# A change to a kernel

A Trainium2 kernel in raw Bass. Each change is traced through the code before it is run; then its result is given, and at the end why.

## The inputs

The reference program's inputs, by name, type and shape:

~~~text
L0_attn_x: float32 [16, 512, 128]
L0_attn_W_in: float32 [128, 512]
L0_attn_b_in: float32 [512]
L0_attn_conv_w: float32 [256, 1, 4]
L0_attn_conv_b: float32 [256]
L0_attn_W_x: float32 [256, 32]
L0_attn_b_x: float32 [32]
L0_attn_W_dt: float32 [256, 256]
L0_attn_b_dt: float32 [256]
L0_attn_A_log: float32 [256, 16]
L0_attn_D: float32 [256]
L0_attn_W_out: float32 [256, 128]
L0_attn_b_out: float32 [128]
L0_ffn_router_w: float32 [8, 128]
L0_ffn_w1: float32 [8, 128, 512]
L0_ffn_b1: float32 [8, 512]
L0_ffn_w2: float32 [8, 512, 128]
L0_ffn_b2: float32 [8, 128]
L1_attn_w_kv: float32 [128, 256]
L1_attn_w_q: float32 [64, 128]
L1_attn_b_q: float32 [64]
L1_attn_w_out: float32 [128, 128]
L1_attn_b_out: float32 [128]
L1_ffn_w_gate: int32 [384, 128]
L1_ffn_w_up: int32 [384, 128]
L1_ffn_w_down: int32 [128, 384]
~~~

## The kernel

This version passes the check below. Parts that the changes do not touch are left out, as marked.

~~~python
import concourse.bass as bass
from concourse import mybir
from contextlib import ExitStack
class Steps:
    def __init__(self, sem, names):
        self.sem, self.names, self.per = sem, list(names), len(names)
    def upto(self, group, name):
        return group * self.per + self.names.index(name) + 1
class Group:
    def __init__(self, off, reg=None, stride=2):
        self.off, self.reg, self.stride, self.par = off, reg, stride, off % 2
    def __add__(self, k):
        return Group(self.off + k, self.reg, self.stride)
    def __sub__(self, k):
        return self + -k
    def __mul__(self, k):
        return k * self.off if self.reg is None else self.reg * (self.stride * k) + k * self.off
    __rmul__ = __mul__
    def __floordiv__(self, k):
        return Group(self.off // k, self.reg, self.stride // k)
    def least(self, k):
        return self.off >= k
def prog(nc, P):
    fp32 = mybir.dt.float32
# ... lines 25 to 31 left out
    B, L, D = x.shape
    DI = P["L0_attn_W_dt"].shape[0]
    NH = DI // 128
    N = 16
    TOK = B * L
    TILES = TOK // 128
    E, FF = P["L0_ffn_b1"].shape
# ... lines 39 to 41 left out
    SEQ = 2
    G = B // SEQ
    GT = SEQ * L
    KT = GT // 128
    TAPS = 4
    PAD = TAPS - 1
    HG = P["w_gateT"].shape[1]
    KH, KF = HG // 128, FF // 128
# ... lines 50 to 54 left out
    TB = L // 128
    BQ = 4
    ctx = ExitStack()
    with ctx:
        here = [ctx]
        def sb(n, s, d=fp32):
            return here[0].enter_context(nc.sbuf_tensor(n, s, d))
        def pb(n, s, d=fp32):
            return here[0].enter_context(nc.psum_tensor(n, s, d))
        def sem(n):
            return ctx.enter_context(nc.semaphore(n))
        slots_in = nc.dram_tensor("slots_in", (SLOTS, D), fp32, kind="Internal").ap()
        slots_out = nc.dram_tensor("slots_out", (SLOTS, D), fp32, kind="Internal").ap()
        xres = sb("xres", [128, TILES, D])
        halfs = sb("halfs", [128, B])
        gidx = sb("gidx", [128, TILES], i32)
        gwt = sb("gwt", [128, TILES])
# ... lines 72 to 77 stand in the diff
        w_out = sb("w_out", [128, NH, D])
        b_out = sb("b_out", [1, D])
        cols = sb("cols", [128, P["cols"].shape[1]])
        c_bin = lambda c: cols[:, c:c + 1]
        c_cb = lambda h: cols[:, 4 + h:5 + h]
        c_bdt = lambda h: cols[:, 6 + h:7 + h]
        c_D = lambda h: cols[:, 8 + h:9 + h]
        c_bx = cols[:, 10:11]
        c_cw = lambda h, k: cols[:, 11 + TAPS * h + k:12 + TAPS * h + k]
        c_alog = cols[:, 19:19 + NH * N]
        rt_w = sb("rt_w", [128, E])
        A = sb("A", [128, NH * N])
        tapb = sb("tapb", [128, NH])
        tri = sb("tri", [128, 128])
        sel = sb("sel", [96, N, 128], bf16)
        half = halfs[:, 0:KT]
        w8 = sb("w8", [128, E])
        stat = sb("stat", [128, KT, 6])
        mv = sb("mv", [128, KT, 2])
        veps = sb("veps", [128, KT])
        nmean = sb("nmean", [128, KT])
        rstd = sb("rstd", [128, KT])
        nmr = sb("nmr", [128, KT])
        xn = sb("xn", [128, KT, D])
# ... lines 102 to 118 stand in the diff
        mv2 = sb("mv2", [128, KT, 2])
        veps2 = sb("veps2", [128, KT])
        nmean2 = sb("nmean2", [128, KT])
# ... lines 122 to 128 stand in the diff
        sm = sb("sm", [128, KT])
        pr = sb("pr", [128, KT])
        sc = sb("sc", [128, KT, E])
        ms = sb("ms", [128, KT])
        oh = sb("oh", [128, KT, E])
# ... lines 134 to 142 left out
        pY = [pb(f"pY{h}", [128, GT]) for h in range(NH)]
        pB = pb("pB", [128, GT])
# ... lines 145 to 161 left out
        w1 = [sb(f"w1{i}", [128, FF]) for i in range(2)]
        w2 = [sb(f"w2{i}", [128, KF, D]) for i in range(2)]
        b1 = [sb(f"b1{i}", [128, KF]) for i in range(2)]
# ... lines 165 to 189 left out
        at = [sb(f"at{i}", [128, BQ * HEADS, SL]) for i in range(2)]
# ... lines 191 to 195 left out
        on = [sb(f"on{i}", [128, BQ, D]) for i in range(2)]
# ... lines 197 to 216 left out
        s_zero = sem("s_zero")
        s_cst = sem("s_cst")
        s_A = sem("s_A")
        s_sel = sem("s_sel")
        s_zr = sem("s_zr")
# ... lines 222 to 232 stand in the diff
                                           "mx", "lm", "sm", "pr", "eq", "ms", "oh", "oc", "rank",
                                           "base", "kept", "lost", "srow", "sidx", "grow", "gidx", "gw"])
        POST_POOL = Steps(sem("post_pool"), ["rstd", "nmr", "carry"] + [f"pre{k}" for k in range(KT)])
        POST_ACT = Steps(sem("post_act"), ["norm", "t0", "t1", "ex"])
        POST_PE = Steps(sem("post_pe"), ["out0", "out1", "t0", "t1", "logits", "cum"])
        m_exp, m_mul, m_scan, m_bc, m_sum = (sem(n) for n in ("m_exp", "m_mul", "m_scan", "m_bc", "m_sum"))
        NS = NH * N
        UE = CAP // 512
# ... lines 241 to 250 left out
        A_DVE = Steps(sem("a_dve"), ["x2", "stats", "aggr", "center"])
        A_POOL = Steps(sem("a_pool"), ["rstd", "nmr"])
        A_ACT = Steps(sem("a_act"), ["norm"] + A_JOBS)
        A_PE = Steps(sem("a_pe"), A_JOBS)
        T_DVE = Steps(sem("t_dve"), [f"qk{d}" for d in range(QH)] + ["s01", "s23", "s", "max", "sub", "den", "rden"] +
                      [f"{n}{l}" for l in range(BQ) for n in ("pv", "o")] + ["norm"])
        T_ACT = Steps(sem("t_act"), ["exp"])
        B_DVE = Steps(sem("b_dve"), ["x3", "stats", "aggr", "center"])
        B_POOL = Steps(sem("b_pool"), ["rstd", "nmr"])
        B_ACT = Steps(sem("b_act"), ["oT", "norm", "xT"])
        B_PE = Steps(sem("b_pe"), ["oT", "proj", "xT"])
        F_PE = Steps(sem("f_pe"), [f"{n}{k}" for k in range(KH) for n in ("g", "u")] + ["down"])
        F_ACT = Steps(sem("f_act"), [f"silu{k}" for k in range(KH)])
        F_DVE = Steps(sem("f_dve"), [f"h{k}" for k in range(KH)] + ["x4"])
# ... lines 265 to 306 left out
        def bank(stage, name):
            return pJ[JOBS[JOB_AT[stage, name]][2]][:, :]
# ... lines 309 to 317 left out
        def settle(eng):
            eng.sem_inc(s_passed, 1)
        def run_groups(eng, main, pre_aux, post_aux):
# ... lines 321 to 337 left out
            for n in range(N):
                post_aux(Group(G - 1), n)
        @block.sync
        def _(sp):
            sp.dma_start(xres[:, 0:KT, :], tiles(x)[:, 0:KT, :]).then_inc(s_x, 16)
            sp.dma_start(cols[:, :], P["cols"]).then_inc(s_w, 16)
# ... lines 344 to 351 left out
            sp.dma_start(b_out[:, :], P["L0_attn_b_out"].rearrange("(a n) -> a n", a=1)).then_inc(s_w, 16)
            sp.dma_start(rt_w[:, :], P["router_wT"]).then_inc(s_w, 16)
            with sp.Fori(1, G) as g:
# ... lines 355 to 360 left out
            sp.wait_ge(POST_DVE.sem, POST_DVE.upto(G - 1, "gw"))
            sp.wait_ge(s_scat, 16 * TILES)
            def weights(e):
                par = e.par
                if e.least(2):
                    sp.wait_ge(e_add, (e - 1) * UE)
                one = lambda n: P[n][bass.ds(e * 1, 1)]
                sp.dma_start(w1[par][:, :], one("L0_ffn_w1").rearrange("a d f -> d (a f)")).then_inc(s_we[par], 16)
                sp.dma_start(w2[par][:, :, :], one("L0_ffn_w2").rearrange("a (k p) d -> p (a k) d", p=128)).then_inc(s_we[par], 16)
                sp.dma_start(b1[par][:, :], one("b1T").rearrange("a p k -> p (a k)")).then_inc(s_we[par], 16)
                sp.dma_start(b2[par][:, :], one("L0_ffn_b2").to_broadcast([128, D])).then_inc(s_we[par], 16)
            def load(t):
                if t.least(2):
# ... lines 374 to 376 left out
            def unit(t):
                if t.off % UE == 0:
# ... lines 379 to 392 left out
        def _(pool):
            pool.memset(ident[:, :], 0.0)
            pool.memset(tri[:, :], 1.0)
            pool.memset(ones[:, :], 1.0)
            pool.memset(halfs[:, :], -0.5)
            pool.memset(sel[:, :, :], 0.0)
# ... lines 399 to 405 stand in the diff
            pool.memset(zero, 0.0).then_inc(s_zr, 1)
            pool.wait_ge(s_cst, 1)
            pool.affine_select(out=ident[:, :], in_=ident[:, :], compare_op=ALU.not_equal, fill=1.0,
                               base=0, pattern=[[-1, 128]], channel_multiplier=1)
# ... lines 410 to 417 left out
            def pre_aux(q, slot):
                if slot == 0:
                    pool.wait_ge(PRE_DVE.sem, PRE_DVE.upto(q, "center"))
                    pool.tensor_tensor(rstd[:, :], veps[:, :], half, ALU.pow).then_inc(PRE_POOL.sem, 1)
# ... lines 422 to 432 stand in the diff
                    pool.tensor_tensor(rstd2[:, :], veps2[:, :], half, ALU.pow).then_inc(POST_POOL.sem, 1)
                    pool.wait_ge(POST_POOL.sem, POST_POOL.upto(q, "rstd"))
                    pool.tensor_tensor(nmr2[:, :], nmean2[:, :], rstd2[:, :], ALU.mult).then_inc(POST_POOL.sem, 1)
                if slot == 10:
                    pool.wait_ge(POST_DVE.sem, POST_DVE.upto(q, "oh"))
                    if q.least(1):
                        pool.wait_ge(POST_PE.sem, POST_PE.upto(q - 1, "cum"))
                        pool.wait_ge(POST_POOL.sem, POST_POOL.upto(q - 1, f"pre{KT - 1}"))
                    settle(pool)
                    pool.tensor_copy(pre[:, 0, :], pre[:, KT, :]).then_inc(POST_POOL.sem, 1)
                    for k in range(KT):
                        pool.wait_ge(POST_POOL.sem, POST_POOL.upto(q, f"pre{k - 1}" if k else "carry"))
                        pool.tensor_tensor(pre[:, k + 1, :], pre[:, k, :], oh[:, k, :], ALU.add).then_inc(POST_POOL.sem, 1)
                if slot == 12:
                    if not q.least(1):
                        pool.wait_ge(s_zero, 16 * 8)
                    pool.wait_ge(POST_ACT.sem, POST_ACT.upto(q, "norm"))
                    pool.wait_ge(POST_DVE.sem, POST_DVE.upto(q, "sidx"))
                    settle(pool)
                    for k in range(KT):
                        pool.indirect_dma_start(out=slots_in, out_offset=bass.IndirectOffsetOnAxis(ap=sidx[:, k:k + 1], axis=0),
# ... lines 454 to 456 left out
            def unit(t):
                if t.least(1):
                    store(t - 1)
            def store(t):
                pool.wait_ge(e_add, (t + 1) * 1)
                settle(pool)
# ... lines 463 to 467 left out
            def blk(j, c):
                if c == 0:
                    if j >= 1:
                        pool.wait_ge(A_DVE.sem, A_DVE.upto(j - 1, "x2"))
                    for l in range(B):
                        pool.indirect_dma_start(out=gx[:, l, :], out_offset=None, in_=slots_out,
                                                in_offset=bass.IndirectOffsetOnAxis(ap=gidx[:, TB * l + j:TB * l + j + 1], axis=0),
                                                bounds_check=SLOTS - 1, oob_is_err=False).then_inc(s_gx[j % 2], 16)
                if c == 1:
                    pool.wait_ge(A_DVE.sem, A_DVE.upto(j, "center"))
                    pool.tensor_tensor(rsA[:, :], veA[:, :], halfs[:, :], ALU.pow).then_inc(A_POOL.sem, 1)
                    pool.wait_ge(A_POOL.sem, A_POOL.upto(j, "rstd"))
                    pool.tensor_tensor(nrA[:, :], nmA[:, :], rsA[:, :], ALU.mult).then_inc(A_POOL.sem, 1)
            def norm_b(t):
                pool.wait_ge(B_DVE.sem, B_DVE.upto(t, "center"))
                pool.tensor_tensor(rsB[:, :], veB[:, :], halfs[:, 0:BQ], ALU.pow).then_inc(B_POOL.sem, 1)
                pool.wait_ge(B_POOL.sem, B_POOL.upto(t, "rstd"))
                pool.tensor_tensor(nrB[:, :], nmB[:, :], rsB[:, :], ALU.mult).then_inc(B_POOL.sem, 1)
            run_last((lambda t: None, lambda t: None), norm_b, lambda t, part: None, blk)
        @block.scalar
        def _(act):
            act.wait_ge(s_w, 16 * NW)
            act.activation(A[:, :], c_alog, ACT.Exp).then_inc(s_A, 1)
            act.wait_ge(s_A, 1)
            act.mul(A[:, :], A[:, :], -1.0)
            for h in range(NH):
                last = act.mul(tapb[:, h:h + 1], c_bin(h), c_cw(h, TAPS - 1))
            last.then_inc(s_A, 1)
            act.wait_ge(s_A, 2)
            act.wait_ge(s_cst, 1)
            def main(g, n):
# ... lines 499 to 514 stand in the diff
                    done(last)
                if slot == 3:
                    for c in range(2):
# ... lines 518 to 523 stand in the diff
                        act.activation(xhp[:, h, c, PAD:PAD + L], bank("PRE", f"xh{j}"), ACT.Identity, bias=c_bin(h))
                        done(act.activation(acc[:, h, c, :], bank("PRE", f"xh{j}"), ACT.Identity, bias=tapb[:, h:h + 1],
                                            scale=c_cw(h, TAPS - 1)))
                if slot == 7:
                    act.wait_ge(PRE_DVE.sem, PRE_DVE.upto(q, f"conv{NH - 1}_{TAPS - 2}"))
                    if q.least(2):
                        act.wait_ge(POST_DVE.sem, POST_DVE.upto(q - 2, "yz1"))
                    for h in range(NH):
                        done(act.activation(u[par][:, h, :].rearrange("p (b t) -> p b t", b=SEQ), acc[:, h, :, :],
                                            ACT.Silu, bias=c_cb(h)))
                if slot in (7, 8):
                    for j in (2 * slot - 14, 2 * slot - 13):
                        h, c = j // 2, j % 2
                        act.wait_ge(PRE_PE.sem, PRE_PE.upto(q, f"z{j}"))
                        done(act.activation(zs[par][:, h, c * 512:(c + 1) * 512], bank("PRE", f"z{j}"), ACT.Silu, bias=c_bin(2 + h)))
                if slot == 9:
                    if q.least(2):
                        act.wait_ge(m_mul, (q - 1) * NS)
                if slot in (9, 10, 11):
                    for j in {9: (0,), 10: (1, 2), 11: (3,)}[slot]:
                        h, c = j // 2, j % 2
# ... lines 545 to 570 stand in the diff
                    act.wait_ge(POST_POOL.sem, POST_POOL.upto(q, "nmr"))
                    if q.least(1):
                        act.wait_ge(s_scat, 16 * KT * q)
                    for k in range(KT):
                        last = act.activation(xn2[:, k, :], xres[:, bass.ds(q * KT + k, 1), :], ACT.Identity,
                                              bias=nmr2[:, k:k + 1], scale=rstd2[:, k:k + 1])
                    done(last)
                if slot == 6:
                    for c in range(2):
                        act.wait_ge(POST_PE.sem, POST_PE.upto(q, f"t{c}"))
                        done(act.copy(xn2T[:, c * 512:(c + 1) * 512], bank("POST", f"t{c}")))
                if slot == 9:
                    act.wait_ge(POST_DVE.sem, POST_DVE.upto(q, "lm"))
                    done(act.activation(ex[:, :, :], lm[:, :, :], ACT.Exp))
            run_groups(act, main, pre_aux, post_aux)
            def unit(t):
                if t.off % UE == 0:
                    act.wait_ge(s_we[(t // UE).par], (t // UE // 2 + 1) * 64)
                if t.least(2):
                    act.wait_ge(e_y, (t - 1) * 1)
                for k in range(KF):
                    act.wait_ge(e_h, t * KF + k + 1)
                    act.activation(he[t.par][:, k, :], pH[k][:, :], ACT.Gelu,
                                   bias=b1[(t // UE).par][:, k:k + 1]).then_inc(e_gelu, 1)
            run_units(act, unit, lambda t: None)
            def blk(j, c):
                done = lambda i: i.then_inc(A_ACT.sem, 1)
                if c == 1:
                    act.wait_ge(A_POOL.sem, A_POOL.upto(j, "nmr"))
                    for l in range(B):
                        last = act.activation(xnA[:, l, :], xres[:, TB * l + j, :], ACT.Identity,
                                              bias=nrA[:, l:l + 1], scale=rsA[:, l:l + 1])
# ... lines 603 to 615 left out
                for i, name in a_jobs(c):
                    act.wait_ge(A_PE.sem, A_PE.upto(j, name))
                    dst, scale, n = out[name]
# ... lines 619 to 623 left out
                    done(act.activation(dst, src, ACT.Copy, scale=scale))
            def att_first(t):
                act.wait_ge(T_DVE.sem, T_DVE.upto(t, "sub"))
                act.activation(at[t % 2][:, :, :], at[t % 2][:, :, :], ACT.Exp).then_inc(T_ACT.sem, 1)
            def proj(t):
                done = lambda i: i.then_inc(B_ACT.sem, 1)
                act.wait_ge(B_PE.sem, B_PE.upto(t, "oT"))
                done(act.copy(oT[:, :], pS1[:, :]))
                act.wait_ge(B_POOL.sem, B_POOL.upto(t, "nmr"))
                for i in range(BQ):
                    l = TB * (BQ * (t % BQ) + i) + t // BQ
                    last = act.activation(xnB[:, i, :], xres[:, l, :], ACT.Identity, bias=nrB[:, i:i + 1], scale=rsB[:, i:i + 1])
                done(last)
                act.wait_ge(B_PE.sem, B_PE.upto(t, "xT"))
                done(act.copy(xnBT[t % 2][:, :], pS1[:, :]))
# ... lines 639 to 648 left out
        def _(dve):
            def stats(src, st, m, ve, nm, S, q):
                done = lambda i: i.then_inc(S.sem, 1)
                settle(dve)
# ... lines 653 to 656 left out
                settle(dve)
                for k in range(KT):
                    last = dve.bn_aggr(m[:, k, :], st[:, k, :])
                done(last)
                dve.wait_ge(S.sem, S.upto(q, "aggr"))
                dve.tensor_scalar(ve[:, :], m[:, :, 1], EPS, None, ALU.add)
                done(dve.tensor_scalar(nm[:, :], m[:, :, 0], -1.0, None, ALU.mult))
            def main(g, n):
# ... lines 665 to 671 stand in the diff
                    dve.tensor_tensor(dB[h][:, :], wu[par][:, h, :], pB[:, :], ALU.mult).then_inc(m_mul, 1)
                for h in range(NH):
                    s = NH * n + h
                    dve.wait_ge(m_exp, g * NS + s + 1)
# ... lines 676 to 682 stand in the diff
                done = lambda i: i.then_inc(PRE_DVE.sem, 1)
                if slot == 0:
                    dve.wait_ge(s_x, 16 * (q + 1))
                    stats(lambda k: xres[:, bass.ds(q * KT + k, 1), :], stat, mv, veps, nmean, PRE_DVE, q)
                if slot in (5, 6):
                    h = slot - 5
                    dve.wait_ge(PRE_ACT.sem, PRE_ACT.upto(q, f"xh{2 * h + 1}"))
                    for k in range(TAPS - 1):
                        if k:
# ... lines 692 to 702 stand in the diff
                own = lambda name: dve.wait_ge(POST_DVE.sem, POST_DVE.upto(q, name))
                row = slice(None)
                here = bass.ds(q * KT, KT)
                if slot == 0:
                    dve.wait_ge(m_sum, (q + 1) * NS)
                    if not q.least(1):
                        dve.wait_ge(s_zero, 16 * 8)
                    if q.least(1):
                        dve.wait_ge(POST_PE.sem, POST_PE.upto(q - 1, "out1"))
                    for h in range(NH):
                        done(dve.scalar_tensor_tensor(out=yz[:, h, :], in0=u[par][:, h, :], scalar=c_D(h), in1=pY[h][:, :],
                                                      op0=ALU.mult, op1=ALU.add))
                    for h in range(NH):
                        own(f"yt{h}")
                        done(dve.tensor_tensor(yz[:, h, :], yz[:, h, :], zs[par][:, h, :], ALU.mult))
                if slot == 2:
                    for c in range(2):
                        dve.wait_ge(POST_PE.sem, POST_PE.upto(q, f"out{c}"))
                        xs = xres[:, bass.ds(q * KT + 4 * c, 4), :]
                        done(dve.tensor_tensor(xs, xs, bank("POST", f"out{c}").rearrange("p (k d) -> p k d", d=D), ALU.add))
                if slot == 3:
                    own("res1")
                    stats(lambda k: xres[:, bass.ds(q * KT + k, 1), :], stat2, mv2, veps2, nmean2, POST_DVE, q)
                by_expert = lambda name: bank("POST", name)[:, 0:KT * E].rearrange("p (k e) -> p k e", e=E)
                bc = lambda t: t[:, :].unsqueeze(2).to_broadcast([128, KT, E])
                if slot == 9:
                    pL = by_expert("logits")
                    dve.wait_ge(POST_PE.sem, POST_PE.upto(q, "logits"))
                    done(dve.tensor_reduce(mx[:, :], pL, AX.X, ALU.max))
                    own("mx")
                    done(dve.tensor_tensor(lm[:, :, :], pL, bc(mx), ALU.subtract))
                if slot == 10:
                    dve.wait_ge(POST_ACT.sem, POST_ACT.upto(q, "ex"))
                    done(dve.tensor_reduce(sm[:, :], ex[:, :, :], AX.X, ALU.add))
                    own("sm")
                    done(dve.reciprocal(pr[:, :], sm[:, :]))
                    own("lm")
                    done(dve.scalar_tensor_tensor(out=sc[:, :, :], in0=ex[:, :, :], scalar=1.0,
                                                  in1=w8[:, :].unsqueeze(1).to_broadcast([128, KT, E]),
                                                  op0=ALU.is_ge, op1=ALU.mult))
                    own("eq")
                    done(dve.tensor_reduce(ms[:, :], sc[:, :, :], AX.X, ALU.max))
                    own("ms")
                    done(dve.tensor_tensor(oh[:, :, :], sc[:, :, :], bc(ms), ALU.is_equal))
                if slot == 12:
                    dve.wait_ge(POST_PE.sem, POST_PE.upto(q, "cum"))
                    done(dve.tensor_tensor(oc[:, :, :], oh[:, :, :], by_expert("cum"), ALU.mult))
                    own("oc")
                    done(dve.tensor_reduce(rank[:, :], oc[:, :, :], AX.X, ALU.add))
                    done(dve.tensor_scalar(base[:, :], ms[:, :], float(-CAP), float(E * CAP - 1), ALU.mult, ALU.add))
                    own("base")
                    done(dve.tensor_scalar(kept[:, :], rank[:, :], float(CAP), None, ALU.is_le))
                    done(dve.tensor_scalar(lost[:, :], rank[:, :], float(CAP), float(SLOTS), ALU.is_gt, ALU.mult))
                    done(dve.tensor_tensor(srow[:, :], base[:, :], rank[:, :], ALU.add))
                    own("srow")
                    if q.least(1):
                        dve.wait_ge(s_scat, 16 * KT * q)
                    done(dve.tensor_tensor(sidx[:, :], srow[:, :], lost[:, :], ALU.add))
                    done(dve.scalar_tensor_tensor(out=grow[:, :], in0=rank[:, :], scalar=float(CAP), in1=base[:, :],
                                                  op0=ALU.min, op1=ALU.add))
# ... lines 763 to 779 left out
            def rows_out(t):
# ... lines 781 to 783 left out
                dve.tensor_tensor(ye[t.par][:, :, :], pE[t.par][:, :].rearrange("p (k d) -> p k d", d=D),
                                  b2[(t // UE).par][:, :].unsqueeze(1).to_broadcast([128, 4, D]), ALU.add).then_inc(e_add, 1)
# ... lines 786 to 795 left out
            dve.tensor_tensor(wk[:, :, :], mask8[:, :].unsqueeze(2).to_broadcast([128, C8, SL]),
                              wkr[:, :].unsqueeze(1).to_broadcast([128, C8, SL]), ALU.mult).then_inc(s_wk, 1)
# ... lines 798 to 809 left out
            def blk(j, c):
                if c == 1:
# ... lines 812 to 818 left out
                    if j >= 1:
                        dve.wait_ge(A_POOL.sem, A_POOL.upto(j - 1, "nmr"))
                    block_stats(A_DVE, j, B, lambda i: TB * i + j, stA, mvA, veA, nmA)
            def att_first(t):
                j, c = t // BQ, t % BQ
                done = lambda i: i.then_inc(T_DVE.sem, 1)
                own = lambda n: dve.wait_ge(T_DVE.sem, T_DVE.upto(t, n))
# ... lines 826 to 838 left out
                own("s23")
                done(dve.tensor_tensor(flat(qk[0]), flat(qk[0]), flat(qk[2]), ALU.add))
                own("s")
                s_ = qk[0][:, :, :, :].rearrange("p l h s -> p (l h) s")
                done(dve.tensor_reduce(am[:, :], s_, AX.X, ALU.max))
                own("max")
                done(dve.tensor_tensor(at[t % 2][:, :, :], s_, am[:, :].unsqueeze(2).to_broadcast([128, BQ * HEADS, SL]), ALU.subtract))
            def att_last(t):
                j = t // BQ
                done = lambda i: i.then_inc(T_DVE.sem, 1)
                own = lambda n: dve.wait_ge(T_DVE.sem, T_DVE.upto(t, n))
                a = at[t % 2]
                dve.wait_ge(T_ACT.sem, T_ACT.upto(t, "exp"))
                done(dve.tensor_reduce(ad[:, :], a[:, :, :], AX.X, ALU.add))
                own("den")
                done(dve.reciprocal(ar[:, :], ad[:, :]))
                for l in range(BQ):
                    if l >= 2:
                        own(f"o{l - 2}")
                    done(dve.tensor_tensor(pv[l % 2][:, :, :, :],
                                           a[:, HEADS * l:HEADS * l + HEADS, :].unsqueeze(2).to_broadcast([128, HEADS, DV, SL]),
                                           vv[j % 2][:, :, :].rearrange("p (h v) s -> p h v s", h=HEADS), ALU.mult))
                    own(f"pv{l}")
                    done(dve.tensor_reduce(oo[t % 2][:, l, :].rearrange("p (v h) -> p h v", h=HEADS), pv[l % 2][:, :, :, :], AX.X, ALU.add))
                own(f"o{BQ - 1}")
                own("rden")
                if t >= 2:
                    dve.wait_ge(B_PE.sem, B_PE.upto(t - 2, "oT"))
                done(dve.tensor_tensor(on[t % 2][:, :, :].rearrange("p l (v h) -> p l v h", h=HEADS),
                                       oo[t % 2][:, :, :].rearrange("p l (v h) -> p l v h", h=HEADS),
                                       ar[:, :].rearrange("p (l h) -> p l h", h=HEADS).unsqueeze(2).to_broadcast([128, BQ, DV, HEADS]), ALU.mult))
# ... lines 870 to 872 left out
            def proj(t):
                dve.wait_ge(B_PE.sem, B_PE.upto(t, "proj"))
                dve.tensor_tensor(tiles_of(t), tiles_of(t), pS2[:, :].rearrange("p (l d) -> p l d", d=D), ALU.add).then_inc(B_DVE.sem, 1)
                dve.wait_ge(B_DVE.sem, B_DVE.upto(t, "x3"))
                if t >= 1:
                    dve.wait_ge(B_POOL.sem, B_POOL.upto(t - 1, "nmr"))
                block_stats(B_DVE, t, BQ, lambda i: TB * (BQ * (t % BQ) + i) + t // BQ, stB, mvB, veB, nmB)
            def gated(t, part):
                if part == 0:
                    for k in range(KH):
# ... lines 883 to 887 left out
                        dve.tensor_tensor(hh[:, k, :], sg[n % 2][:, :], pU[n % 2][:, :], ALU.mult).then_inc(F_DVE.sem, 1)
                else:
                    dve.wait_ge(F_PE.sem, F_PE.upto(t, "down"))
                    dve.tensor_tensor(tiles_of(t), tiles_of(t), pS2[:, :].rearrange("p (l d) -> p l d", d=D), ALU.add).then_inc(F_DVE.sem, 1)
            run_last((att_first, att_last), proj, gated, blk)
        @block.tensor
        def _(pe):
            pe.wait_ge(s_w, 16 * NW)
            pe.wait_ge(s_sel, 3)
            def bcast(g, n):
# ... lines 898 to 916 stand in the diff
                        last = pe.matmul(pY[h][:, c * 512:(c + 1) * 512], ident[:, :], hs[s % NB][:, c * 512:(c + 1) * 512],
                                         start=(n == 0), stop=(n == N - 1))
                    last.then_inc(m_sum, 1)
            def job(q, stage, name, emit):
                after(pe, q - 1 if stage == "PRE" else q + 1, stage, name)
                emit(bank(stage, name)).then_inc((PRE_PE if stage == "PRE" else POST_PE).sem, 1)
# ... lines 923 to 935 left out
            def pre_aux(q, slot):
                us = [u[q.par][:, k, :] for k in range(NH)]
                if slot == 2:
                    pe.wait_ge(PRE_ACT.sem, PRE_ACT.upto(q, "norm"))
                    for c in range(2):
                        job(q, "PRE", f"t{c}", transposed(xn, c))
                if slot in (3, 4):
                    if slot == 3:
                        pe.wait_ge(PRE_ACT.sem, PRE_ACT.upto(q, "t1"))
                    h = slot - 3
                    for c in range(2):
                        job(q, "PRE", f"xh{2 * h + c}", projected([w_in[:, h * 128:(h + 1) * 128]], [xnT[:, :]], c))
                if slot in (6, 7):
                    h = slot - 6
                    for c in range(2):
                        job(q, "PRE", f"z{2 * h + c}", projected([w_in[:, DI + h * 128:DI + (h + 1) * 128]], [xnT[:, :]], c))
                for j in {8: (0,), 9: (1, 2), 10: (3,)}.get(slot, ()):
                    if j == 0:
                        pe.wait_ge(PRE_ACT.sem, PRE_ACT.upto(q, "u1"))
                    h, c = j // 2, j % 2
                    job(q, "PRE", f"dt{j}", projected([w_dt[:, k, h * 128:(h + 1) * 128] for k in range(NH)], us, c))
                if slot in (10, 11):
                    job(q, "PRE", f"b{slot - 10}", projected([w_b[:, k, :] for k in range(NH)], us, slot - 10, 96))
            def post_aux(q, slot):
                if slot == 1:
                    pe.wait_ge(POST_DVE.sem, POST_DVE.upto(q, "yz1"))
                    for c in range(2):
                        def emit(out):
                            for k in range(4):
                                o = out[:, k * 128:(k + 1) * 128]
                                for h in range(NH):
                                    pe.matmul(o, yz[:, h, (4 * c + k) * 128:(4 * c + k + 1) * 128], w_out[:, h, :], start=(h == 0), stop=False)
                                last = pe.matmul(o, ones[0:1, :], b_out[:, :], start=False, stop=True)
# ... lines 969 to 981 left out
                if slot == 11:
                    pe.wait_ge(POST_DVE.sem, POST_DVE.upto(q, "oh"))
# ... lines 984 to 1004 left out
            def up(t):
# ... lines 1006 to 1009 left out
                for k in range(KF):
                    if t.least(1):
                        pe.wait_ge(e_gelu, (t - 1) * KF + k + 1)
                    pe.matmul(pH[k][:, :], w1[par][:, k * 128:(k + 1) * 128], xeT[t.par][:, :], start=True, stop=True).then_inc(e_h, 1)
# ... lines 1014 to 1112 left out
def kernel(**inputs):
    import numpy as _np
# ... lines 1115 to 1118 left out
    a = {k: _np.ascontiguousarray(v) for k, v in inputs.items()}
    put = {n: a[n] for n in _NAMES}
    cont = _np.ascontiguousarray
    by_col = lambda v: v.reshape(-1, 128).T
    b_x = _np.tile(_np.tile(a["L0_attn_b_x"][16:32], 2), 4).reshape(128, 1)
    put["cols"] = cont(_np.concatenate([
        by_col(a["L0_attn_b_in"]), by_col(a["L0_attn_conv_b"]), by_col(a["L0_attn_b_dt"]), by_col(a["L0_attn_D"]), b_x,
        a["L0_attn_conv_w"].reshape(2, 128, 4).transpose(1, 0, 2).reshape(128, 8),
        a["L0_attn_A_log"].reshape(2, 128, 16).transpose(1, 0, 2).reshape(128, 32)], axis=1))
    put["router_wT"] = cont(a["L0_ffn_router_w"].T)
    put["b1T"] = cont(a["L0_ffn_b1"].reshape(8, 4, 128).transpose(0, 2, 1))
    put["w_qT"] = cont(a["L1_attn_w_q"].T)
    put["bq"] = a["L1_attn_b_q"].reshape(1, -1)
    put["w_outT"] = cont(a["L1_attn_w_out"].T)
    put["bo"] = a["L1_attn_b_out"].reshape(1, -1)
    put["wkr"] = cont(_np.repeat(a["L1_attn_w_kv"][0:9, 0:16].T, 8, axis=0))
    put["mask8"] = _np.tile(_np.eye(8, dtype=_np.float32), (16, 1))
# ... lines 1136 to 1138 left out
    P = {n: nc.dram_tensor(f"in_{n}_dram", v.shape, _mybir.dt.from_np(v.dtype), kind="ExternalInput").ap() for n, v in put.items()}
    P["out"] = nc.dram_tensor("out_0_dram", (16, 512, 128), _mybir.dt.float32, kind="ExternalOutput").ap()
# ... lines 1141 to 1144 left out
~~~

## The check

Each version is built for the chip and then run in the instruction-level simulator with its race detector on. The run must end, and the outputs must be finite and agree with the reference within bounds. A version can fail by a data race, a semaphore race, a deadlock, NaN or inf, wrong values, a read of memory that it has not written, or a refusal by the build. The simulator fills memory that was never written with NaN and refuses most reads of bytes that still belong to an earlier tile.

## Change 1, to the kernel above

~~~diff
--- before.py
+++ after.py
@@ -72,6 +72,10 @@
         ident = sb("ident", [128, 128])
         ones = sb("ones", [128, 128])
         here[0] = ExitStack()
+        NA, NB = 8, 4
+        dA = [sb(f"dA{i}", [128, SEQ, L]) for i in range(NA)]
+        dB = [sb(f"dB{i}", [128, GT]) for i in range(NH)]
+        hs = [sb(f"hs{i}", [128, GT]) for i in range(NB)]
         w_in = sb("w_in", [128, 2 * DI])
         w_dt = sb("w_dt", [128, NH, DI])
         w_b = sb("w_b", [128, NH, 96])
@@ -102,17 +106,13 @@
         xnT = sb("xnT", [128, GT])
         xhp = sb("xhp", [128, NH, SEQ, PAD + L])
         acc = sb("acc", [128, NH, SEQ, L])
-        Bf = sb("Bf", [96, GT])
-        Br = sb("Br", [96, GT])
+        Bf = acc[0:96, 0, :, :].rearrange("p b t -> p (b t)")
+        Br = acc[0:96, 1, :, :].rearrange("p b t -> p (b t)")
         u = [sb(f"u{i}", [128, NH, GT]) for i in range(2)]
         zs = [sb(f"zs{i}", [128, NH, GT]) for i in range(2)]
         dl = [sb(f"dl{i}", [128, NH, GT]) for i in range(2)]
         wu = [sb(f"wu{i}", [128, NH, GT]) for i in range(2)]
         Bs = [sb(f"Bs{i}", [96, GT], bf16) for i in range(2)]
-        NB = 4
-        dA = [sb(f"dA{i}", [128, SEQ, L]) for i in range(NB)]
-        dB = [sb(f"dB{i}", [128, GT]) for i in range(NH)]
-        hs = [sb(f"hs{i}", [128, GT]) for i in range(NB)]
         yz = sb("yz", [128, NH, GT])
         zero = yz[:, :, :].rearrange("p h t -> p (h t)")[:, 0:SLOTS // 8 * D // 128]
         stat2 = sb("stat2", [128, KT, 6])
@@ -122,7 +122,7 @@
         rstd2 = sb("rstd2", [128, KT])
         nmr2 = sb("nmr2", [128, KT])
         xn2 = sb("xn2", [128, KT, D])
-        xn2T = sb("xn2T", [128, GT])
+        xn2T = xn[:, :, :].rearrange("p k d -> p (k d)")
         mx = sb("mx", [128, KT])
         lm = sb("lm", [128, KT, E])
         ex = sb("ex", [128, KT, E])
@@ -222,11 +222,11 @@
         s_out = sem("s_out")
         s_scat = sem("s_scat")
         PRE_DVE = Steps(sem("pre_dve"), ["stats", "aggr", "center"] +
-                        [f"conv{h}_{k}" for h in range(NH) for k in range(TAPS - 1)] + ["delta", "w"])
-        PRE_POOL = Steps(sem("pre_pool"), ["rstd", "nmr", "part2", "part3"])
+                        [f"conv{h}_{k}" for h in range(NH) for k in range(TAPS - 1)] + ["delta0", "delta1", "w0", "w1"])
+        PRE_POOL = Steps(sem("pre_pool"), ["rstd", "nmr", "part2", "cast2", "cast2b", "part3", "cast3"])
         PRE_ACT = Steps(sem("pre_act"), ["norm", "t0", "t1", "xh0", "xh1", "xh2", "xh3", "u0", "u1",
-                                         "z0", "z1", "z2", "z3", "dt0", "dt1", "dt2", "dt3", "b0", "b1",
-                                         "cast1", "spexp", "spln", "cast2", "cast3"])
+                                         "z0", "z1", "z2", "z3", "dt0", "dt1", "dt2", "dt3", "b0",
+                                         "spexp0", "b1", "cast1", "spexp1", "spln0", "spln1"])
         PRE_PE = Steps(sem("pre_pe"), ["t0", "t1", "xh0", "xh1", "xh2", "xh3", "z0", "z1", "z2", "z3",
                                        "dt0", "dt1", "dt2", "dt3", "b0", "b1"])
         POST_DVE = Steps(sem("post_dve"), ["yt0", "yt1", "yz0", "yz1", "res0", "res1", "stats", "aggr", "center",
@@ -399,7 +399,7 @@
             pool.memset(pre[:, :, :], 0.0)
             for h in range(NH):
                 pool.memset(xhp[:, h, :, 0:PAD], 0.0)
-            for b in range(NB):
+            for b in range(NA):
                 pool.memset(dA[b][:, :, 0:1], 0.0)
             pool.iota(w8[:, :], pattern=[[-1, E]], base=E, channel_multiplier=0,
                       allow_small_or_imprecise_dtypes=True).then_inc(s_cst, 1)
@@ -422,11 +422,22 @@
                     pool.wait_ge(PRE_POOL.sem, PRE_POOL.upto(q, "rstd"))
                     pool.tensor_tensor(nmr[:, :], nmean[:, :], rstd[:, :], ALU.mult).then_inc(PRE_POOL.sem, 1)
                 if slot == 13:
+                    own = lambda name: pool.wait_ge(PRE_POOL.sem, PRE_POOL.upto(q, name))
+                    done = lambda i: i.then_inc(PRE_POOL.sem, 1)
+                    bs = Bs[q.par]
                     pool.wait_ge(PRE_ACT.sem, PRE_ACT.upto(q, "cast1"))
-                    pool.tensor_tensor(Br[:, :], Bf[:, :], Bs[q.par][:, :], ALU.subtract).then_inc(PRE_POOL.sem, 1)
-                if slot == 14:
-                    pool.wait_ge(PRE_ACT.sem, PRE_ACT.upto(q, "cast2"))
-                    pool.tensor_tensor(Br[:, :], Br[:, :], Bs[q.par][:, :], ALU.subtract).then_inc(PRE_POOL.sem, 1)
+                    done(pool.tensor_tensor(Br, Bf, bs[:, :], ALU.subtract))
+                    own("part2")
+                    settle(pool)
+                    done(pool.tensor_copy(bs[32:64, :], Br[32:64, :]))
+                    own("cast2")
+                    settle(pool)
+                    done(pool.tensor_copy(bs[64:96, :], Br[64:96, :]))
+                    own("cast2b")
+                    done(pool.tensor_tensor(Br, Br, bs[:, :], ALU.subtract))
+                    own("part3")
+                    settle(pool)
+                    done(pool.tensor_copy(bs[64:96, :], Br[64:96, :]))
             def post_aux(q, slot):
                 if slot == 3:
                     pool.wait_ge(POST_DVE.sem, POST_DVE.upto(q, "center"))
@@ -499,16 +510,18 @@
                 for h in range(NH):
                     s = NH * n + h
                     if s == 0:
-                        act.wait_ge(PRE_DVE.sem, PRE_DVE.upto(g, "delta"))
-                    if g.least(1) or s >= NB:
-                        act.wait_ge(m_scan, g * NS + s - NB + 1)
-                    act.activation(dA[s % NB][:, :, 1:L], dl[g.par][:, h, :].rearrange("p (b t) -> p b t", b=SEQ)[:, :, 1:L],
+                        act.wait_ge(PRE_DVE.sem, PRE_DVE.upto(g, "delta1"))
+                    if g.least(1) or s >= NA:
+                        act.wait_ge(m_scan, g * NS + s - NA + 1)
+                    act.activation(dA[s % NA][:, :, 1:L], dl[g.par][:, h, :].rearrange("p (b t) -> p b t", b=SEQ)[:, :, 1:L],
                                    ACT.Exp, scale=A[:, N * h + n:N * h + n + 1]).then_inc(m_exp, 1)
             def pre_aux(q, slot):
                 par = q.par
                 done = lambda i: i.then_inc(PRE_ACT.sem, 1)
                 if slot == 1:
                     act.wait_ge(PRE_POOL.sem, PRE_POOL.upto(q, "nmr"))
+                    if q.least(3):
+                        act.wait_ge(POST_PE.sem, POST_PE.upto(q - 3, "logits"))
                     for k in range(KT):
                         last = act.activation(xn[:, k, :], xres[:, bass.ds(q * KT + k, 1), :], ACT.Identity,
                                               bias=nmr[:, k:k + 1], scale=rstd[:, k:k + 1])
@@ -518,6 +531,8 @@
                         act.wait_ge(PRE_PE.sem, PRE_PE.upto(q, f"t{c}"))
                         done(act.copy(xnT[:, c * 512:(c + 1) * 512], bank("PRE", f"t{c}")))
                 if slot in (4, 5):
+                    if slot == 4 and q.least(1):
+                        act.wait_ge(PRE_POOL.sem, PRE_POOL.upto(q - 1, "cast3"))
                     for j in (2 * slot - 8, 2 * slot - 7):
                         h, c = j // 2, j % 2
                         act.wait_ge(PRE_PE.sem, PRE_PE.upto(q, f"xh{j}"))
@@ -545,26 +560,27 @@
                         act.wait_ge(PRE_PE.sem, PRE_PE.upto(q, f"dt{j}"))
                         act.activation(dl[par][:, h, c * 512:(c + 1) * 512], bank("PRE", f"dt{j}"), ACT.Abs, bias=c_bdt(h))
                         done(act.activation(wu[par][:, h, c * 512:(c + 1) * 512], bank("PRE", f"dt{j}"), ACT.Relu, bias=c_bdt(h)))
-                if slot in (11, 12):
-                    for c in (slot - 11,):
-                        act.wait_ge(PRE_PE.sem, PRE_PE.upto(q, f"b{c}"))
-                        done(act.activation(Bf[:, c * 512:(c + 1) * 512], bank("PRE", f"b{c}")[0:96, :], ACT.Identity, bias=c_bx[0:96]))
+                def b_out(c):
+                    act.wait_ge(PRE_PE.sem, PRE_PE.upto(q, f"b{c}"))
+                    done(act.activation(Bf[:, c * 512:(c + 1) * 512], bank("PRE", f"b{c}")[0:96, :], ACT.Identity, bias=c_bx[0:96]))
+                def softplus(h, func, scale, bias, wait):
+                    d = dl[par][:, h, :]
+                    act.wait_ge(PRE_ACT.sem, PRE_ACT.upto(q, wait))
+                    done(act.activation(d, d, func, scale=scale, bias=bias))
+                if slot == 11:
+                    act.wait_ge(PRE_ACT.sem, PRE_ACT.upto(q, "u1"))
+                    b_out(0)
+                    softplus(0, ACT.Exp, -1.0, 0.0, "dt1")
                 if slot == 12:
+                    b_out(1)
                     act.wait_ge(PRE_ACT.sem, PRE_ACT.upto(q, "b1"))
                     if q.least(2):
                         act.wait_ge(m_bc, (q - 1) * N)
-                    done(act.copy(Bs[par][:, :], Bf[:, :]))
-                    done(act.activation(dl[par][:, :, :], dl[par][:, :, :], ACT.Exp, scale=-1.0))
-                    act.wait_ge(PRE_ACT.sem, PRE_ACT.upto(q, "spexp"))
-                    done(act.activation(dl[par][:, :, :], dl[par][:, :, :], ACT.Ln, bias=1.0))
+                    done(act.copy(Bs[par][:, :], Bf))
+                    softplus(1, ACT.Exp, -1.0, 0.0, "dt3")
                 if slot == 13:
-                    act.wait_ge(PRE_POOL.sem, PRE_POOL.upto(q, "part2"))
-                    for c in range(1, 3):
-                        last = act.copy(Bs[par][32 * c:32 * c + 32, :], Br[32 * c:32 * c + 32, :])
-                    done(last)
-                if slot == 14:
-                    act.wait_ge(PRE_POOL.sem, PRE_POOL.upto(q, "part3"))
-                    done(act.copy(Bs[par][64:96, :], Br[64:96, :]))
+                    for h in range(NH):
+                        softplus(h, ACT.Ln, 1.0, 1.0, f"spexp{h}")
             def post_aux(q, slot):
                 done = lambda i: i.then_inc(POST_ACT.sem, 1)
                 if slot == 4:
@@ -665,7 +681,7 @@
                 par = g.par
                 dve.wait_ge(m_bc, g * N + n + 1)
                 if n == 0:
-                    dve.wait_ge(PRE_DVE.sem, PRE_DVE.upto(g, "w"))
+                    dve.wait_ge(PRE_DVE.sem, PRE_DVE.upto(g, "w1"))
                 for h in range(NH):
                     if g.least(1) or n:
                         dve.wait_ge(m_scan, g * NS + NH * (n - 1) + h + 1)
@@ -676,7 +692,7 @@
                     dve.wait_ge(m_mul, g * NS + s + 1)
                     if g.least(1) or s >= NB:
                         dve.wait_ge(m_sum, g * NS + s - NB + 1)
-                    dve.tensor_tensor_scan(hs[s % NB][:, :], dA[s % NB][:, :, :].rearrange("p b t -> p (b t)"), dB[h][:, :], 0.0,
+                    dve.tensor_tensor_scan(hs[s % NB][:, :], dA[s % NA][:, :, :].rearrange("p b t -> p (b t)"), dB[h][:, :], 0.0,
                                            ALU.mult, ALU.add).then_inc(m_scan, 1)
             def pre_aux(q, slot):
                 par = q.par
@@ -692,11 +708,13 @@
                             dve.wait_ge(PRE_DVE.sem, PRE_DVE.upto(q, f"conv{h}_{k - 1}"))
                         done(dve.scalar_tensor_tensor(out=acc[:, h, :, :], in0=xhp[:, h, :, k:k + L], scalar=c_cw(h, k),
                                                       in1=acc[:, h, :, :], op0=ALU.mult, op1=ALU.add))
-                if slot == 13:
-                    dve.wait_ge(PRE_ACT.sem, PRE_ACT.upto(q, "spln"))
-                    done(dve.tensor_tensor(dl[par][:, :, :], dl[par][:, :, :], wu[par][:, :, :], ALU.add))
-                    dve.wait_ge(PRE_DVE.sem, PRE_DVE.upto(q, "delta"))
-                    done(dve.tensor_tensor(wu[par][:, :, :], dl[par][:, :, :], u[par][:, :, :], ALU.mult))
+                if slot == 14:
+                    for h in range(NH):
+                        dve.wait_ge(PRE_ACT.sem, PRE_ACT.upto(q, f"spln{h}"))
+                        done(dve.tensor_tensor(dl[par][:, h, :], dl[par][:, h, :], wu[par][:, h, :], ALU.add))
+                    for h in range(NH):
+                        dve.wait_ge(PRE_DVE.sem, PRE_DVE.upto(q, f"delta{h}"))
+                        done(dve.tensor_tensor(wu[par][:, h, :], dl[par][:, h, :], u[par][:, h, :], ALU.mult))
             def post_aux(q, slot):
                 par = q.par
                 done = lambda i: i.then_inc(POST_DVE.sem, 1)
@@ -898,19 +916,21 @@
                 if g.least(1) or n:
                     pe.wait_ge(m_mul, g * NS + NH * n)
                 if n == 0:
-                    pe.wait_ge(PRE_ACT.sem, PRE_ACT.upto(g, "cast3"))
+                    pe.wait_ge(PRE_POOL.sem, PRE_POOL.upto(g, "cast3"))
                 for c in range(2):
                     last = pe.matmul(pB[:, c * 512:(c + 1) * 512], sel[:, n, :], Bs[g.par][:, c * 512:(c + 1) * 512],
                                      start=True, stop=True)
                 last.then_inc(m_bc, 1)
             def main(g, n):
-                if n == 0:
+                if n == 0 and not g.least(1):
                     bcast(g, 0)
                 if n + 1 < N:
                     bcast(g, n + 1)
-                if n == 0 and g.least(1):
-                    pe.wait_ge(POST_DVE.sem, POST_DVE.upto(g - 1, "yt1"))
+                elif g.reg is not None or g.off + 1 < G:
+                    bcast(g + 1, 0)
                 for h in range(NH):
+                    if n == 0 and g.least(1):
+                        pe.wait_ge(POST_DVE.sem, POST_DVE.upto(g - 1, f"yt{h}"))
                     s = NH * n + h
                     pe.wait_ge(m_scan, g * NS + s + 1)
                     for c in range(2):
~~~

### Trace

1. Hunks in order.
- `dA` grows from 4 to `NA = 8` buffers; `dA`, `dB`, `hs` move to the head of the stack.
- `Bf`, `Br` become views of `acc[0:96, 0]` and `acc[0:96, 1]`.
- `xn2T` becomes a view of `xn`.
- Step lists: PRE_DVE gains per-head names, PRE_POOL has 7, PRE_ACT 24.
- The `dA` memset loop runs to `NA`.
- GpSimd slot 13 takes cast2 and cast3 into `Bs`.
- ScalarE `main` waits on "delta1" and uses `NA`.
- ScalarE slot 1 gains a wait on POST "logits" of q-3; slot 4 a wait on "cast3" of q-1.
- ScalarE slots 11 to 13: softplus per head; cast2 and cast3 leave.
- VectorE waits on "w1", reads `dA[s % NA]`, and delta/w move to slot 14.
- TensorE waits on PRE_POOL "cast3", issues `bcast(g + 1, 0)` at n=15, and waits on `yt{h}` per head.

2. Sizes. B=16, L=512, NH=2, GT=1024, KT=8, G=8, NS=32. Four more `dA` cost 16 KiB a partition; `Bf`, `Br`, `xn2T` free 12 KiB. The total cannot be formed.

3. Counts. ScalarE increments in order: norm, t0, t1, xh0-3, u0, u1, z0-3, dt0, dt1, dt2, then slot 11 gives dt3, b0, spexp0; slot 12 gives b1, cast1, spexp1; slot 13 gives spln0, spln1. That is 24, in list order. GpSimd gives rstd, nmr, then five `done` calls for part2, cast2, cast2b, part3, cast3. VectorE gives delta0, delta1, w0, w1. All three lists agree.

4. Which groups share a trip? The body of `run_groups` is left out. The printed waits bound it. ScalarE `main(g, 0)` waits for "delta1" of g, which follows ScalarE's own spln of `pre_aux(g)`, so `pre_aux(g)` precedes `main(g)`. ScalarE `pre_aux(q)` slot 9 waits `m_mul >= (q - 1) * NS`, the end of `main(q-2)`. So `pre_aux(g+1)` runs in trip g. `post_aux(q)` waits `m_sum >= (q + 1) * NS`, and the tail runs `post_aux(Group(G - 1), n)`, so trip g carries `post_aux(g-1)`. The TensorE `job` line fits: PRE q pairs with q-1, POST q with q+1.

5. `xn` and `xn2T` share bytes. In trip g: slot 1, ScalarE writes `xn` (pre g+1, "norm"); slot 2, TensorE transposes it ("t0", "t1"); slot 6, ScalarE writes `xn2T` (post g-1); later TensorE reads it for "logits". Does the slot 6 write follow the transposes? ScalarE waited in slot 3 on `PRE_PE.upto(q, f"t{c}")`, which covers them and, through TensorE's wait on "norm", its own earlier write. That direction is closed by the slot 3 wait.

6. The other direction: the slot 1 write of `pre_aux(q)` in trip q-1 against the last "logits" read. The last POST group before it ran in trip q-2 and is group q-3. The new line waits `POST_PE.upto(q - 3, "logits")`: for q=3, 0*6+5=5; for q=5, 17; for q=7, 29. For q=0, 1, 2 no POST ran earlier (post 0 is in trip 1, after pre 2 slot 1), so `q.least(3)` skips nothing needed. The same value is implied by ScalarE's POST slot 9 wait on "lm", which VectorE signals after waiting on "logits". In the tail, `post_aux(7)` writes `xn2T` after logits of group 6 by that "lm" wait. The logits matmul itself is left out.

7. `Bf` on `acc[:, 0]`. Earlier accessors in group q: ScalarE writes (xh), VectorE conv, and the ScalarE Silu reads u0, u1. Slot 11 waits "u1" before `b_out(0)`; Silu had waited on `conv1_2`. So `Bf` is written after all of them. `Br` on `acc[:, 1]` is first written by GpSimd after "cast1", value 21 of the group, above u1 at 9. ScalarE's queue is strict FIFO by the Trainium skill page "PSUM — Partial Sum Buffer", and each increment sits on the producing instruction. The first read of `Br` follows `own("part2")`.

8. Does the next group's `acc` write overtake GpSimd? ScalarE slot 4 of q waits `PRE_POOL.upto(q - 1, "cast3")`: q=1 gives 7, q=7 gives 49. cast3 is the last read of `Br` and follows every `Bf` read in the chain; ScalarE's own read "cast1" lies upstream of part2. Slot 5 comes later in the same queue, and VectorE conv waits on "xh1" or "xh3".

9. GpSimd chain. Every instruction after the first has an `own(...)` wait on its predecessor, so no cross-core read depends on queue order. Copies are SBUF to SBUF, fp32 to bf16, with input and output at the same start, 32 or 64, over 32 partitions. No PSUM operand appears. Values: rows 0-31 hold hi, rows 32-63 bf16(Bf-hi), rows 64-95 the third term, as before. `Bs[par]` against the old reader: the `m_bc >= (q - 1) * N` wait precedes cast1. Bcasts still count 16 a group in order, so `bcast(q-2, 15)` is number (q-1)*16; for q=2 that is 16, issued at n=14 of trip 0.

10. Removed blocks. ScalarE slots 13 and 14 lose waits on "part2" and "part3"; step 8's wait replaces them for `acc`. Old GpSimd slot 14 loses its "cast2" wait, now `own`.

11. Softplus. Exp on head 0 waits "dt1", head 1 "dt3"; each increment sits on the Relu after the Abs that writes `dl`, the order the FIFO queue gives. Ln waits `spexp{h}`. VectorE waits `spln{h}`, then `delta{h}`. `bias=0.0` and `scale` are immediates, which the Trainium skill page "ScalarE: Activation LUTs" lists as accepted. The formula relu + ln(1+exp(-|x|)) is unchanged.

12. `dA` ring. NS=32 is a multiple of 8, so `s % NA` is continuous across groups. g=0, s=8 waits `m_scan >= 1`, the scan that read `dA[0]`. g=1, s=0 waits 25, scan 24, buffer 0. g=7, s=31 waits 248, scan 247, buffer 7. Column 0 is set for all eight before the `s_cst` increment. ScalarE may now run four slots ahead of the scans; its `xn`, `acc` and `dl` writes carry their own waits.

13. Early `bcast(g + 1, 0)`. It waits `m_mul >= (g + 1) * 32`, the last read of `pB`. VectorE issues those multiplies at n=15 after `m_bc >= g*16+16`, already given at n=14, and neither needs TensorE's n=15 sums. It also waits cast3 of g+1, from GpSimd slot 13, which needs cast1 in slot 12 and TensorE "b1" in slot 11: all earlier, so no cycle. For g=7 with a static group, 8 < 8 is false and the call is skipped. Whether the dynamic loop ends before group 7 is in left-out lines.

14. `pY[h]` start at n=0 waits `yt{h}` of g-1. `yt{h}` is the only printed reader of `pY[h]`, and each `pY[h]` is 4 KiB, two banks of its own if allocated on a bank boundary. TensorE writing `pY[0]` beside VectorE reading `pY[1]` touches different banks.

15. Weighing. No printed line gives a race, a miscount or a cycle. The riskiest new access is the slot 1 write of `xn` over `xn2T`, closed by the `q - 3` "logits" wait; next is `acc` reuse, closed by the "cast3" wait. Remaining doubt lies in 4 KiB of extra SBUF and the left-out loop bounds. The forecast is a pass.

Verdict before the run: it passes the check (chance of passing: 73 in 100).

### Result

The version failed with a data race.

~~~text
RaceCondition: Serialization hazard (Pool instruction with Q7 core 2 reading SBUF partitions 32-47 then Pool instruction with Q7 core 0 reading SBUF partitions 32-47): the earlier instruction completes at semaphore $109 >= 128 and engine Pool has only waited for $109 >= 0 when the current instruction issues; two Q7 cores both reading, or both writing, the same 16 SBUF partitions at the same time can corrupt data and hang the Pool engine (seen on trn2 hardware). Make the Pool engine wait for the earlier instruction's completion before it issues the current one.
Earlier instruction:
I-418 :  PL DMACopy out=[dt.float32@slots_in_set:[[128, 12288], [1, 128]]] in=[dt.float32@xn2_set+896:[[1024, 128], [1, 128]], dt.int32@sidx_set+7:[[8, 128], [1, 1]], R[Pool_val_12287_416]] queue=qPoolDynamic mode=Copy oob_is_err=False cce_op=AluOpType.bypass single_packet=False ant_dge_precooked=False  update:S[s_scat]+=16
Current instruction:
I-423 :  PL TensorCopy out=[dt.bfloat16@Bs0_set+32768:[[1024, 32], [1, 1024]]] in=[dt.float32@acc_set+66560:[[2048, 32], [1, 1024]]]  update:S[pre_pool]++1
~~~

## Trying a fix

I-418 is the last scatter of `post_aux(0)` slot 12 and reads `sidx`. It completes at `s_scat` $109 >= 128, which is 16 * 8. I-423 writes `Bs0` from `Br[32:64]`, so it is "cast2" of `pre_aux(2)`, slot 13 of the same trip. Q7 cores count from the operand's start partition: core 0 serves partitions 32-47 in the copy, core 2 in the scatter. `own("part2")` counts only `PRE_POOL`; Pool never waited on `s_scat`. The change's offset copies on Pool set this off. Pool must wait for all scatters issued, 16 * KT * (q - 1), before the first offset copy; one wait there covers all three. The last `pre` add also lacks a direct Pool wait, as does "cast3" before the next full-width instruction.

~~~diff
--- before.py
+++ after.py
@@ -429,4 +429,7 @@
                     done(pool.tensor_tensor(Br, Bf, bs[:, :], ALU.subtract))
                     own("part2")
+                    if q.least(2):
+                        pool.wait_ge(POST_POOL.sem, POST_POOL.upto(q - 2, f"pre{KT - 1}"))
+                        pool.wait_ge(s_scat, 16 * KT * (q - 1))
                     settle(pool)
                     done(pool.tensor_copy(bs[32:64, :], Br[32:64, :]))
@@ -439,4 +442,5 @@
                     settle(pool)
                     done(pool.tensor_copy(bs[64:96, :], Br[64:96, :]))
+                    own("cast3")
             def post_aux(q, slot):
                 if slot == 3:
~~~

For q=2 the wait is 128, the value in the message; for q=7 it is 768, the scatters of groups 0 to 5. All were issued in slot 12 or earlier, and the next scatter is issued after the wait, so neither a cycle nor a semaphore race follows. No step is added and no space is used. The remaining risk is a second fault behind the first, in the left-out group loop or an access that the run had not yet reached. Chance of passing: 80 in 100.

The patched version passed the check.

The run confirms that waiting on `s_scat` before the first offset copy closes the fault; the version was not run on a chip. The patch cures it and keeps the casts on GpSimd. It gives up the overlap between the previous scatters and these casts, and holds every later Pool instruction too. The added `POST_POOL` wait and `own("cast3")` were not tested alone, so no run shows that either was needed.

## Why change 1 failed

The rule that decides the case comes from the message: two Q7 cores must not both read, or both write, the same 16 partitions at once. Different buffers do not help. Cores are counted from the operand's start partition.

Before the change, ScalarE did the sliced casts, and the GpSimd subtracts that followed the same scatter started at partition 0. Each partition then stayed with one core, so these lines needed no wait on `s_scat`.

A chip could be harmed: the message says that this can corrupt data and hang the Pool engine, as seen on trn2, and the Trainium skill page "GPSIMD Engine Reference" says that consecutive Pool instructions do not hold the cores together.

The trace in hindsight. Step 9 went wrong: "Every instruction after the first has an `own(...)` wait on its predecessor, so no cross-core read depends on queue order." It checked the chain only against itself. It noted starts "32 or 64" as a legality point and treated core order as a matter of shared data alone. No step visited the GpSimd neighbours in the slot before: the `indirect_dma_start` loop of `post_aux` slot 12, which step 4 had already placed in the same trip as `pre_aux(g+1)`.

The printed code showed it: no printed GpSimd line of the failing version waits on `s_scat`; the printed waits belong to `sp`, `act` and `dve`. The copies are the first printed GpSimd compute instructions with a start other than 0. Step 10 listed the waits that left ScalarE but not the protection that the engine itself gave. Step 15's "No printed line gives a race" is therefore false. The counts in steps 3, 8 and 12 hold, but none of them compares Q7 cores.

To carry over. When a change puts an instruction on GpSimd, or moves an operand's start partition there, work out which Q7 core now serves which 16 partitions. Check it against every earlier Pool instruction not yet waited for, indirect DMAs included, and check the later Pool instructions against it in the same way. Look for two different cores that both read, or both write, the same 16 partitions, even where the buffers differ.
